# Residual rows kept in the output tensor, layer-two rows added by an accumulating DMA, and four PSUM banks for the T product

A Trainium2 kernel in raw Bass, reviewed for correctness before it was run.

## The reference

~~~python
import numpy as np
import jax
import jax.numpy as jnp
def _softmax(x, axis=-1):
    return jax.nn.softmax(x, axis=axis)
def _gelu(x):
    return jax.nn.gelu(x, approximate=True)
def _silu(x):
    return jax.nn.silu(x)
def _sigmoid(x):
    return jax.nn.sigmoid(x)
def _layernorm(x, axis=-1, eps=1e-5):
    m = jnp.mean(x, axis=axis, keepdims=True)
    v = jnp.var(x, axis=axis, keepdims=True)
    return (x - m) / jnp.sqrt(v + eps)
def _scatter_add(tgt, idx, src, axis=0):
    return tgt.at[idx].add(src)
def _segment_sum(src, seg, n):
    return jax.ops.segment_sum(src, seg, n)
kernel_name = 'mk_adj_preln_d2_adj_512_576a16'
def setup_inputs(seed: int = 0):
    np.random.seed(seed)
    _w = jnp.asarray
    def _rec_inputs():
        import jax
        import jax.numpy as jnp
        _gk = jax.random.key(seed)
        x = -0.0002928 + 1 * jax.random.normal(jax.random.fold_in(_gk, 1), (4096, 512), jnp.float32)
        _w = (1.0 + jnp.arange(4096, dtype=jnp.float32)) ** -0.5
        _w = _w / _w.mean()
        _pij = jnp.clip(0.00390625 * _w[:, None] * _w[None, :], 0.0, 1.0)
        _a = jax.random.uniform(jax.random.fold_in(_gk, 2), (4096, 4096)) < _pij
        _a = jnp.logical_or(_a, jnp.swapaxes(_a, -1, -2))
        _a = jnp.logical_or(_a, jnp.eye(4096, dtype=bool))
        _af = _a.astype(jnp.float32)
        _af = _af * jax.random.uniform(jax.random.fold_in(_gk, 3), (4096, 4096), jnp.float32, 0.05, 5.41998)
        adj = _af
        return x, adj
    x, adj = _rec_inputs()
    def _L0_gnn_setup():
        import jax, jax.numpy as jnp
        import numpy as np
        N = 8192
        DIM_IN = 512
        DIM_Q = 512
        DIM_K = 512
        key = jax.random.key(seed)
        ks = jax.random.split(key, 9)
        s = 0.02
        return {'x': jax.random.normal(ks[0], (N, DIM_IN), dtype=jnp.float32), 'adj_matrix': jax.random.normal(ks[1], (N, N), dtype=jnp.float32), 'spatial_matrix': jax.random.normal(ks[2], (N, N), dtype=jnp.float32), 'Wq': jax.random.normal(ks[3], (DIM_IN, DIM_Q), dtype=jnp.float32) * s, 'bq': jax.random.normal(ks[4], (DIM_Q,), dtype=jnp.float32) * s, 'Wk': jax.random.normal(ks[5], (DIM_IN, DIM_K), dtype=jnp.float32) * s, 'bk': jax.random.normal(ks[6], (DIM_K,), dtype=jnp.float32) * s, 'Wv': jax.random.normal(ks[7], (DIM_IN, DIM_K), dtype=jnp.float32) * s, 'bv': jax.random.normal(ks[8], (DIM_K,), dtype=jnp.float32) * s}
    _L0_gnn_all = _L0_gnn_setup()
    _L0_gnn_in = {k: v for k, v in _L0_gnn_all.items() if k in ('Wq', 'bq', 'Wk', 'bk', 'Wv', 'bv', )}
    del _L0_gnn_all
    def _L1_gnn_setup():
        import jax, jax.numpy as jnp
        import numpy as np
        NHEADS = 8
        OUT_FEATURES = 64
        ALPHA = 0.2
        NEG_INF = -10000000000.0
        key = jax.random.key(seed)
        k1, k2, k3, k4, k5 = jax.random.split(key, 5)
        n, in_f = (4096, 512)
        x = jax.random.normal(k1, (n, in_f), dtype=jnp.float32)
        adj = (jax.random.uniform(k2, (n, n)) < 0.01).astype(jnp.float32)
        weight = jax.random.normal(k3, (in_f, NHEADS * OUT_FEATURES), dtype=jnp.float32) * (1.0 / np.sqrt(in_f))
        linear_i = jax.random.normal(k4, (1, NHEADS, OUT_FEATURES), dtype=jnp.float32) * 0.1
        linear_j = jax.random.normal(k5, (1, NHEADS, OUT_FEATURES), dtype=jnp.float32) * 0.1
        return {'x': x, 'adj': adj, 'weight': weight, 'linear_i': linear_i, 'linear_j': linear_j}
    _L1_gnn_all = _L1_gnn_setup()
    _L1_gnn_in = {k: v for k, v in _L1_gnn_all.items() if k in ('weight', 'linear_i', 'linear_j', )}
    del _L1_gnn_all
    return {
        "x": x,
        "adj": adj,
        "L0_gnn_Wq": _L0_gnn_in["Wq"],
        "L0_gnn_bq": _L0_gnn_in["bq"],
        "L0_gnn_Wk": _L0_gnn_in["Wk"],
        "L0_gnn_bk": _L0_gnn_in["bk"],
        "L0_gnn_Wv": _L0_gnn_in["Wv"],
        "L0_gnn_bv": _L0_gnn_in["bv"],
        "L1_gnn_weight": _L1_gnn_in["weight"],
        "L1_gnn_linear_i": _L1_gnn_in["linear_i"],
        "L1_gnn_linear_j": _L1_gnn_in["linear_j"],
    }
def reference(x, adj, L0_gnn_Wq, L0_gnn_bq, L0_gnn_Wk, L0_gnn_bk, L0_gnn_Wv, L0_gnn_bv, L1_gnn_weight, L1_gnn_linear_i, L1_gnn_linear_j):
    import jax
    import jax.numpy as jnp
    def _L0_gnn_ref(x, adj_matrix, spatial_matrix, Wq, bq, Wk, bk, Wv, bv):
        import jax, jax.numpy as jnp
        import numpy as np
        N = 8192
        DIM_IN = 512
        DIM_Q = 512
        DIM_K = 512
        query = x @ Wq + bq
        key = x @ Wk + bk
        value = x @ Wv + bv
        scale = 1.0 / jnp.sqrt(jnp.asarray(query.shape[-1], dtype=query.dtype))
        a = query @ key.T * scale
        a = a + adj_matrix + spatial_matrix
        attn = jax.nn.softmax(a, axis=-1)
        return attn @ value
    def _L1_gnn_ref(x, adj, weight, linear_i, linear_j):
        import jax, jax.numpy as jnp
        import numpy as np
        NHEADS = 8
        OUT_FEATURES = 64
        ALPHA = 0.2
        NEG_INF = -10000000000.0
        n = x.shape[0]
        wh = (x @ weight).reshape(n, NHEADS, OUT_FEATURES)
        awh_i = (wh * linear_i).sum(axis=2)
        awh_j = (wh * linear_j).sum(axis=2)
        e = jax.nn.leaky_relu(awh_i[:, None, :] + awh_j[None, :, :], negative_slope=ALPHA)
        e = e + ((1.0 - adj) * NEG_INF)[:, :, None]
        a = jax.nn.softmax(e, axis=1)
        out = jnp.einsum('ijh,jhf->ihf', a, wh)
        return out.reshape(n, NHEADS * OUT_FEATURES)
    h = jnp.maximum(_layernorm(x, axis=-1), 0.0)
    x = x + _L0_gnn_ref(h, adj, adj, L0_gnn_Wq, L0_gnn_bq, L0_gnn_Wk, L0_gnn_bk, L0_gnn_Wv, L0_gnn_bv)
    h = jnp.maximum(_layernorm(x, axis=-1), 0.0)
    x = x + _L1_gnn_ref(h, adj, L1_gnn_weight, L1_gnn_linear_i, L1_gnn_linear_j)
    return x
_drawn_inputs = setup_inputs
def setup_inputs(seed=0):
    import zlib
    import numpy as np
    out = dict(_drawn_inputs(seed))
    spreads = {}
    factors = {'L0_gnn_Wq': 7.789,
     'L0_gnn_bq': 8.0,
     'L0_gnn_Wk': 7.742,
     'L0_gnn_bk': 8.0,
     'L0_gnn_bv': 3.063}
    for name, (base, spread) in spreads.items():
        noise = np.random.default_rng([zlib.crc32(name.encode()), seed]).standard_normal(out[name].shape)
        drawn = base * np.exp(spread * noise) if base else spread * noise
        out[name] = jnp.asarray(drawn.astype(out[name].dtype))
    for name, factor in factors.items():
        out[name] = (out[name] * factor).astype(out[name].dtype)
    return out
~~~

## The kernel before

This version passed the check below.

Parts that the change does not touch are left out, as marked.

~~~python
from contextlib import ExitStack
import concourse.bass as bass
from concourse import mybir
N, D, P = 4096, 512, 128
H, F = 8, 64
C = D // P
NT = N // P
BW = 512
NB = N // BW
Q = 4
NG = NT // Q
LAG = 2
SLOTS = 4
EPS = 1e-5
ALPHA = 0.2
BIG = 1e10
HALF = 0.5 / float(D) ** 0.5
G_UP = 1024.0
W_UP = 256.0
V_UP = 16.0
P_UP = 32768.0
class Count:
# ... lines 23 to 37 left out
        self.t, self.par, self.n = 2 * k + off, off % 2, k + off // 2
def build(nc, x, adj, wq, bq, wk, bk, wv, bv, w1, lin_i, lin_j, out):
    f32, f16 = mybir.dt.float32, mybir.dt.float16
    i32, u32 = mybir.dt.int32, mybir.dt.uint32
    ALU, ACT, AX = mybir.AluOpType, mybir.ActivationFunctionType, mybir.AxisListType
    RMAX = bass.bass_isa.ReduceOp.max
    ds = bass.ds
    tt_dram = nc.dram_tensor("tt_scratch", (NT, P, 2 * C * P), f16, kind="Internal").ap()
    aijt_dram = nc.dram_tensor("aijt_scratch", (2 * H, N), f32, kind="Internal").ap()
    x1_dram = nc.dram_tensor("x1_scratch", (N, D), f32, kind="Internal").ap()
    wh_dram = nc.dram_tensor("wh_scratch", (N, D), f32, kind="Internal").ap()
    with ExitStack() as ctx:
        def sb(name, shape, dt):
            return ctx.enter_context(nc.sbuf_tensor(name, shape, dt))
        def sem(name):
            return ctx.enter_context(nc.semaphore(name))
        ht = sb("ht", [P, 2, C, N], f16)
        v = sb("v", [P, 2, NT, D], f16)
        rows = sb("rows", [P, 2, N], f32)
# ... lines 57 to 61 left out
        xt = sb("xt", [P, 2, D], f32)
        x1 = sb("x1", [P, D], f32)
        whs = sb("whs", [P, D], f32)
        bvb = sb("bvb", [P, D], f32)
# ... lines 66 to 97 left out
        flag = sb("flag", [P, 1], i32)
        vraw = v[:, :, :, :].rearrange("p a b c -> p (a b c)").bitcast(f32)
        wraw = vraw[:, 0:4 * C * D].rearrange("p (m c n) -> p m c n", m=4, c=C)
        wt = vraw[:, 4 * C * D:6 * C * D].rearrange("p (m c n) -> p m c n", m=2, c=C)
        bkb = vraw[:, 6 * C * D:6 * C * D + C * P].rearrange("p (c n) -> p c n", c=C)
        linb = xt[:, :, :]
        w1lin = [vraw[:, 7 * C * D:8 * C * D].rearrange("p (c n) -> p c n", c=C), wraw[:, 1]]
        wvp = work[:, :].rearrange("p (a c n) -> p a c n", a=2, c=C)
        pt = work[:, :].rearrange("p (s a n) -> p s a n", s=SLOTS, a=2)
        split = gmat[:, :, :, :].rearrange("p a c n -> p (a c n)").rearrange("p (s a n) -> p s a n", s=SLOTS, a=2)
        pre = rows[:, :, :].rearrange("p a b -> p (a b)")
        xg = pre[:, 0:2 * Q * D].rearrange("p (s q n) -> p s q n", s=2, q=Q)
        hs = pre[:, 4096:4096 + Q * D].bitcast(f16).rearrange("p (q a n) -> p q a n", q=Q, a=2)
        tst = pre[:, 6144:8192].bitcast(f16).rearrange("p (q a c n) -> p q a c n", q=Q, a=2, c=C)
        y = h1s[:, :, :].rearrange("p a n -> p (a n)").bitcast(f32)
        ttmp = [x1[:, :], y]
        bq_row, bk_row = x1[:, :], y
        w2b = whs
        rtmp = h1t[:, :, :, :].rearrange("p a c n -> p (a c n)").bitcast(f32)
        x1all = ht[:, :, :, :].rearrange("p a c n -> p (a c n)").bitcast(f32)\
            .rearrange("p (t n) -> p t n", n=D)
        gath = vraw.rearrange("p (t n) -> p t n", n=D)
        bank = [ctx.enter_context(nc.psum_tensor(f"bank{i}", [P, BW], f32)) for i in range(8)]
        qk_ps, av_ps, wh_ps, aij_ps = bank[0:4], bank[4], bank[6], bank[7]
        wt_ps, g_ps, fold_ps, v_ps, t_ps = bank[2:8], bank[2:6], bank[6], bank[0:4], bank[6:8]
        big = ht[:, :, :, :].rearrange("p a c n -> p (a c n)").bitcast(f32)
        ajb = [big[:, 0:N], big[:, N:2 * N]]
        terms = [rows[:, 1], big[:, 2 * N:3 * N]]
        offs = rows[:, 0]
        ptf = work[:, :].bitcast(f32)[:, 0:2 * BW].rearrange("p (s n) -> p s n", s=2)
        aijt = big[:, 3 * N:3 * N + BW]
        x_rows = x.rearrange("(t p) d -> t p d", p=P)
        x_groups = x.rearrange("(g q p) d -> g p q d", q=Q, p=P)
        adj_rows = adj.rearrange("(t p) n -> t p n", p=P)
        x1_rows = x1_dram.rearrange("(t p) d -> t p d", p=P)
        wh_rows = wh_dram.rearrange("(t p) d -> t p d", p=P)
        out_rows = out.rearrange("(t p) d -> t p d", p=P)
        w_in = [sem(f"w{m}_in") for m in range(4)]
        b_rows_in, bkcol_in, lin_in, bv_in = sem("b_rows_in"), sem("bkcol_in"), sem("lin_in"), sem("bv_in")
        w1lin_ok, wij_ok = sem("w1lin_ok"), sem("wij_ok")
        ident_ok, consts_ok, ident_0, u_ok = sem("ident_ok"), sem("consts_ok"), sem("ident_0"), sem("u_ok")
        wt_mm, wt_act, wt_dve, bkb_ok = sem("wt_mm"), sem("wt_act"), sem("wt_dve"), sem("bkb_ok")
        g_mm, fold_mm, g_hi, g_lo, fold_ok = sem("g_mm"), sem("fold_mm"), sem("g_hi"), sem("g_lo"), sem("fold_ok")
        r_ok = sem("r_ok")
# ... lines 142 to 144 left out
        h_hi, h_lo = sem("h_hi"), sem("h_lo")
        ht_in = [sem(f"ht{q}_in") for q in range(Q)]
        v_mm, v_hi, v_lo = sem("v_mm"), sem("v_hi"), sem("v_lo")
        t_mm, t_tmp, t_hi, t_lo, t_out = sem("t_mm"), sem("t_tmp"), sem("t_hi"), sem("t_lo"), sem("t_out")
        adj_in = [[sem(f"adj{p}{g}_in") for g in range(NB)] for p in range(2)]
        tb_in = [sem("tb0_in"), sem("tb1_in")]
        x_in = [sem("x0_in"), sem("x1_in")]
        qk_done, s_done, shift_ok, exp_done = sem("qk_done"), sem("s_done"), sem("shift_ok"), sem("exp_done")
        p_hi, p_lo, av_done = sem("p_hi"), sem("p_lo"), sem("av_done")
        pt_in = [sem(f"pt{s}_in") for s in range(SLOTS)]
        xb_ok, x1_ok, x1_out = sem("xb_ok"), sem("x1_ok"), sem("x1_out")
        x1_stats, rstd1_ok, h1_ok = sem("x1_stats"), sem("rstd1_ok"), sem("h1_ok")
        h1_hi, h1_lo, h1t_in, wh_mm, wh_ok, wh_out, aij_ok = (
            sem("h1_hi"), sem("h1_lo"), sem("h1t_in"), sem("wh_mm"), sem("wh_ok"), sem("wh_out"), sem("aij_ok"))
        dve_step, pool_step = sem("dve_step"), sem("pool_step")
        dve_stood, pool_stood, sp_stood = sem("dve_stood"), sem("pool_stood"), sem("sp_stood")
        red_ok, redall_ok, flag_ok = sem("red_ok"), sem("redall_ok"), sem("flag_ok")
        x1all_in = [sem(f"x1all{g}_in") for g in range(NG)]
        gath_in = [sem(f"gath{g}_in") for g in range(NG)]
        sum_ok, out_out = sem("sum_ok"), sem("out_out")
        ajt_mm, ajt_ok, ajt_out = sem("ajt_mm"), sem("ajt_ok"), sem("ajt_out")
        gen_wh_in, gen_adj_in, gen_x1_in, gen_off = sem("gen_wh_in"), sem("gen_adj_in"), sem("gen_x1_in"), sem("gen_off")
        gen_aj_in = [sem("gen_aj0_in"), sem("gen_aj1_in")]
        gen_sum, gen_term, gen_shift, gen_exp = sem("gen_sum"), sem("gen_term"), sem("gen_shift"), sem("gen_exp")
        gen_tr, gen_pt, gen_av, gen_y, gen_out = sem("gen_tr"), sem("gen_pt"), sem("gen_av"), sem("gen_y"), sem("gen_out")
        gen_step = sem("gen_step")
        block = ctx.enter_context(nc.Block())
        def general(eng):
            eng.wait_ge(flag_ok, 1)
            return eng.value_load(flag[0:1, 0:1], min_val=0, max_val=1) > 0
        LOOPS = NT // 2 - 1
# ... lines 176 to 190 left out
        def _(sp):
# ... lines 192 to 238 left out
            for g in range(NG):
# ... lines 240 to 244 left out
                if g == NG - 3:
                    sp.wait_ge(xg_used, NT)
                    sp.wait_ge(wij_ok, 1)
                    load_row(0)
            sp.wait_ge(t_out, 16 * NG)
            for q in range(Q):
                sp.wait_ge(ht_in[q], 16 * NG)
            load_row(1)
            def transpose(ta, g):
                sp.wait_ge(p_lo, NB * ta.t + g + 1)
                sp.sem_inc(sp_stood, 1)
                if not (isinstance(ta.t, int) and ta.t == 0 and g < SLOTS):
                    sp.wait_ge(av_done, NB * ta.t + g + 1 - SLOTS)
                    sp.sem_inc(sp_stood, 1)
                sp.dma_start_transpose(pt[:, g % SLOTS].rearrange("p a (b n) -> p (a b) n", n=P),
                                       split[:, g % SLOTS].rearrange("p a n -> p (a n)"))\
                    .then_inc(pt_in[g % SLOTS], 16)
            def transpose_h1(tl):
                sp.wait_ge(h1_lo, tl.t + 1)
                sp.sem_inc(sp_stood, 1)
                if not (isinstance(tl.t, int) and tl.t == 0):
                    sp.wait_ge(wh_mm, tl.t)
                    sp.sem_inc(sp_stood, 1)
                sp.dma_start_transpose(h1t[:, :, :, :].rearrange("p a c n -> p (a c) n"),
                                       h1s[:, :, :].rearrange("p a n -> p (a n)")).then_inc(h1t_in, 16)
            def step(tq, ta, tl, last=False):
                more = tq is not None and not last
                for g in range(NB):
                    if ta is not None:
                        transpose(ta, g)
                    if ta is not None and more:
                        sp.dma_start(rows[:, ta.par, g * BW:(g + 1) * BW],
                                     adj_rows[ta.t + 2][:, g * BW:(g + 1) * BW]).then_inc(adj_in[ta.par][g], 16)
                    if tl is not None and g == 1:
                        sp.wait_ge(x1_ok, tl.t + 1)
                        sp.dma_start(x1_rows[tl.t], x1[:, :]).then_inc(x1_out, 16)
                    if tl is not None and g == 3:
                        transpose_h1(tl)
                        if tq is not None:
                            sp.dma_start(xt[:, tl.par], x_rows[tl.t + 2]).then_inc(x_in[tl.par], 16)
                    if tl is not None and g == 6:
                        sp.wait_ge(wh_ok, tl.t + 1)
                        sp.dma_start(wh_rows[tl.t], whs[:, :]).then_inc(wh_out, 16)
                if more:
                    sp.wait_ge(qk_done, NB * (tq.t + 1))
                    sp.dma_start(tb[:, tq.par].rearrange("p a c n -> p (a c n)"), tt_dram[tq.t + 2])\
                        .then_inc(tb_in[tq.par], 16)
# ... lines 292 to 296 left out
                step(Tile(k, 2), Tile(k, 1), Tile(k, 0))
                step(Tile(k, 3), Tile(k, 2), Tile(k, 1))
            tq, ta, tl = Tile(0, NT - 2), Tile(0, NT - 3), Tile(0, NT - 4)
            for g in range(NB):
                transpose(ta, g)
                sp.dma_start(rows[:, ta.par, g * BW:(g + 1) * BW],
                             adj_rows[ta.t + 2][:, g * BW:(g + 1) * BW]).then_inc(adj_in[ta.par][g], 16)
                if g == 1:
                    sp.wait_ge(x1_ok, tl.t + 1)
                    sp.dma_start(x1_rows[tl.t], x1[:, :]).then_inc(x1_out, 16)
                if g == 3:
                    transpose_h1(tl)
                    sp.dma_start(xt[:, tl.par], x_rows[tl.t + 2]).then_inc(x_in[tl.par], 16)
                if g == 6:
                    sp.wait_ge(wh_ok, tl.t + 1)
                    sp.dma_start(wh_rows[tl.t], whs[:, :]).then_inc(wh_out, 16)
            step(Tile(0, NT - 1), Tile(0, NT - 2), Tile(0, NT - 3), last=True)
            sp.wait_ge(qk_done, NB * NT)
            sp.wait_ge(x1_out, 16 * (NT - 2))
            for g in range(NG - 1):
                sp.dma_start(x1all[:, g * Q:(g + 1) * Q], x1_rows[g * Q:(g + 1) * Q].rearrange("t p n -> p t n"))\
                    .then_inc(x1all_in[g], 16)
            step(None, Tile(0, NT - 1), Tile(0, NT - 2))
            step(None, None, Tile(0, NT - 1))
            sp.wait_ge(x1_out, 16 * NT)
            sp.wait_ge(wh_out, 16 * NT)
            with sp.If(general(sp)):
                for g in range(NG - 1):
                    sp.wait_ge(x1all_in[g], 16)
                for b in range(C):
                    sp.wait_ge(ajt_ok, b + 1)
                    for n in range(NG):
                        t = NG * b + n
                        sp.dma_start(aijt_dram[:, t * P:(t + 1) * P],
                                     aijt[n * 2 * H:(n + 1) * 2 * H, b * P:(b + 1) * P]).then_inc(ajt_out, 16)
                sp.wait_ge(ajt_out, 16 * NT)
                sp.wait_ge(av_done, NB * NT)
                sp.dma_start(gath, wh_rows.rearrange("t p n -> p t n")).then_inc(gen_wh_in, 16)
                sp.wait_ge(p_lo, NB * NT)
                with sp.Fori(0, NT) as t:
                    sp.dma_start(offs, adj_rows[ds(t, 1)].rearrange("t p n -> p (t n)")).then_inc(gen_adj_in, 16)
                    sp.dma_start(x1[:, :], x1_rows[ds(t, 1)].rearrange("t p n -> p (t n)")).then_inc(gen_x1_in, 16)
                    for h in range(H):
                        if h >= 2:
                            sp.wait_ge(gen_sum, H * t + h - 1)
                        sp.dma_start(ajb[h % 2], aijt_dram[H + h:H + h + 1, :].rearrange("a n -> (a n)")
                                     .partition_broadcast(P)).then_inc(gen_aj_in[h % 2], 16)
                    sp.wait_ge(gen_y, H * t + H)
                    sp.dma_start(out_rows[ds(t, 1)].rearrange("t p n -> p (t n)"), y).then_inc(gen_out, 16)
                sp.wait_ge(gen_out, 16 * NT)
            with sp.Else():
                g = NG - 1
                sp.dma_start(x1all[:, g * Q:(g + 1) * Q], x1_rows[g * Q:(g + 1) * Q].rearrange("t p n -> p t n"))\
                    .then_inc(x1all_in[g], 16)
                for g in range(NG):
                    sp.wait_ge(sum_ok, g + 1)
                    sp.dma_start(out_rows[g * Q:(g + 1) * Q].rearrange("t p n -> p t n"),
                                 x1all[:, g * Q:(g + 1) * Q]).then_inc(out_out, 16)
                sp.wait_ge(out_out, 16 * NG)
        @block.gpsimd
        def _(pool):
            step_n = Count(pool_step)
            def settle():
                pool.wait_ge(pool_step, step_n.now())
            pool.memset(ident[:, :], 0.0).then_inc(ident_0, 1)
            pool.memset(mhalf[:, :], -0.5)
            pool.iota(block_base[:, :], pattern=[[BW, NB]], base=0, channel_multiplier=0,
                      allow_small_or_imprecise_dtypes=True).then_inc(consts_ok, 1)
            pool.wait_ge(ident_0, 1)
            pool.affine_select(out=ident[:, :], in_=ident[:, :], compare_op=ALU.not_equal, fill=1.0,
                               base=0, pattern=[[-1, P]], channel_multiplier=1).then_inc(ident_ok, 1)
            pool.wait_ge(consts_ok, 1)
            def rsqrt(n, stats_sem, value, done):
                pool.wait_ge(stats_sem, value)
                pool.sem_inc(pool_stood, 1)
                step_n.inc(nc.gpsimd.tensor_scalar(rstd[:, 0:n], mv[:, 0:n, 1], EPS, None, op0=ALU.add))
                settle()
                nc.gpsimd.tensor_tensor(rstd[:, 0:n], rstd[:, 0:n], mhalf[:, 0:n], ALU.pow).then_inc(done, 1)
            def t_low(g):
                for c in range(C):
                    pool.wait_ge(t_hi, 4 * g + c + 1)
                    nc.gpsimd.tensor_tensor(
                        tst[:, :, 1, c, :], ttmp[c % 2].rearrange("p (q n) -> p q n", q=Q),
                        tst[:, :, 0, c, :], ALU.subtract).then_inc(t_lo, 1)
            rsqrt(Q, x_stats, 1, rstd_ok)
            pool.wait_ge(w_in[3], 16)
            pool.wait_ge(lin_in, 16 * 2)
            nc.gpsimd.tensor_tensor(w1lin[0], wraw[:, 3], linb[:, 0].unsqueeze(1).broadcast_to([P, C, D]),
                                    ALU.mult).then_inc(w1lin_ok, 1)
            rsqrt(Q, x_stats, 2, rstd_ok)
            rsqrt(Q, x_stats, 3, rstd_ok)
            pool.wait_ge(u_ok, 1)
            nc.gpsimd.tensor_tensor(w1lin[1], wraw[:, 3], linb[:, 1].unsqueeze(1).broadcast_to([P, C, D]),
                                    ALU.mult).then_inc(w1lin_ok, 1)
            t_low(0)
            with pool.Fori(1, NG - 2) as g:
                step_n.enter(g - 1, 1)
                rsqrt(Q, x_stats, g + 3, rstd_ok)
                t_low(g)
            step_n.leave(NG - 3)
            t_low(NG - 2)
            t_low(NG - 1)
            def step(tq, ta, tl):
                if ta is None and tl is None:
                    pool.wait_ge(bv_in, 16)
                if ta is not None:
                    pool.wait_ge(x_in[ta.par], 16 * (ta.n + 1))
                    nc.gpsimd.tensor_tensor(xt[:, ta.par], xt[:, ta.par], bvb[:, :], ALU.add).then_inc(xb_ok, 1)
                if tl is not None:
                    rsqrt(1, x1_stats, tl.t + 1, rstd1_ok)
            main_phase(pool, step, (step_n,), (2,))
            pool.wait_ge(red_ok, 1)
            nc.gpsimd.partition_all_reduce(redall[:, :], red[:, :], P, RMAX).then_inc(redall_ok, 1)
            pool.wait_ge(wh_out, 16 * NT)
            with pool.If(general(pool)):
                pool.wait_ge(gen_out, 16 * NT)
            with pool.Else():
                pool.wait_ge(av_done, NB * NT)
                for t in range(NT):
                    pool.indirect_dma_start(out=gath[:, t], out_offset=None, in_=wh_dram[:, :],
                                            in_offset=bass.IndirectOffsetOnAxis(idx_all[:, t:t + 1], 0))\
                        .then_inc(gath_in[t // Q], 16)
        @block.scalar
        def _(act):
            for n in range(C + C // 2):
                act.wait_ge(wt_mm, n + 1)
                nc.scalar.activation(wt[:, n // C, n % C], wt_ps[n % 6][:, :], ACT.Copy).then_inc(wt_act, 1)
            def h_high(g, par, q):
                act.wait_ge(h_ok, Q * g + q + 1)
                if not (isinstance(g, int) and g == 0):
                    act.wait_ge(ht_in[q], 16 * g)
                nc.scalar.activation(hs[:, q, 0], xg[:, par, q], ACT.Relu).then_inc(h_hi, 1)
            def g_high(c):
                act.wait_ge(g_mm, c + 1)
                nc.scalar.activation(gmat[:, 0, c], g_ps[c][:, :], ACT.Copy, scale=HALF * G_UP).then_inc(g_hi, 1)
            def w_high(m, dst, done):
                act.wait_ge(w_in[m], 16)
                nc.scalar.activation(dst[:, 0], wraw[:, m], ACT.Copy, scale=W_UP).then_inc(done, 1)
            def group(g, par, more=True):
                for q in range(Q):
                    act.wait_ge(v_mm, Q * g + q + 1)
                    nc.scalar.activation(v[:, 0, ds(Q * g + q, 1), :].rearrange("p a n -> p (a n)"), v_ps[q][:, :],
                                         ACT.Copy, scale=V_UP / W_UP).then_inc(v_hi, 1)
                    if more and q < 2:
                        h_high(g + 2, par, q)
                for c in range(C):
                    act.wait_ge(t_tmp, C * g + c + 1)
                    if c == 0 and not (isinstance(g, int) and g == 0):
                        act.wait_ge(t_out, 16 * g)
# ... lines 446 to 494 left out
            with act.If(general(act)):
                def add(t, h):
                    act.wait_ge(gen_aj_in[h % 2], 16 * (H // 2 * t + h // 2 + 1))
                    if h >= 2:
                        act.wait_ge(gen_tr, NB * (H * t + h - 1))
                    nc.scalar.activation(terms[h % 2], ajb[h % 2], ACT.Identity,
                                         bias=aij[:, ds(t, 1), h:h + 1].rearrange("p a b -> p (a b)")).then_inc(gen_sum, 1)
                with act.Fori(0, NT) as t:
                    add(t, 0)
                    for h in range(H):
# ... lines 505 to 509 left out
                        for g in range(NB):
                            act.wait_ge(gen_tr, NB * (H * t + h) + g + 1)
                            if NB * h + g >= 2:
                                act.wait_ge(gen_av, NB * (H * t + h) + g - 1)
                            nc.scalar.activation(ptf[:, g % 2], bank[g % 4][:, :], ACT.Copy).then_inc(gen_pt, 1)
                    act.wait_ge(gen_av, NB * H * (t + 1))
        @block.vector
        def _(dve):
# ... lines 518 to 543 left out
            def r_of(g, par, q):
                if not (isinstance(g, int) and g == 0 and q == 0):
                    dve.wait_ge(xg_used, Q * g + q)
                nc.vector.scalar_tensor_tensor(rtmp, xg[:, par, q], 0.0, w2b[:, :], ALU.max, ALU.mult,
                                               accum_out=r_all[:, ds(Q * g + q, 1)]).then_inc(xg_used, 1)
            def v_low(g, q):
                dve.wait_ge(v_hi, 4 * g + q + 1)
                nc.vector.scalar_tensor_tensor(
                    v[:, 1, ds(4 * g + q, 1), :].rearrange("p a n -> p (a n)"), v_ps[q][:, :], V_UP / W_UP,
                    v[:, 0, ds(4 * g + q, 1), :].rearrange("p a n -> p (a n)"), ALU.mult, ALU.subtract).then_inc(v_lo, 1)
            def t_evict(g, c):
                dve.wait_ge(t_mm, C * g + c + 1)
                if not (isinstance(g, int) and g == 0 and c < 2):
                    dve.wait_ge(t_lo, C * g + c - 1)
                nc.vector.tensor_scalar(ttmp[c % 2], t_ps[c % 2][:, :], 1.0 / G_UP, u_half[:, c:c + 1],
                                        op0=ALU.mult, op1=ALU.add).then_inc(t_tmp, 1)
            def group(g, par, uses=None):
                if uses is not None:
                    stats_of(g + 2, par, uses)
                for q in range(Q):
                    v_low(g, q)
                    if uses is not None and q < 2:
                        ln_apply(g + 2, par, q)
                    if uses is not None and q == 1:
# ... lines 568 to 595 left out
            for c in range(C // 2, C):
                dve.wait_ge(wt_mm, C + c + 1)
                nc.vector.tensor_copy(wt[:, 1, c], wt_ps[(C + c) % 6][:, :]).then_inc(wt_dve, 1)
            stats_of(0, 0, 1)
            for q in range(Q):
# ... lines 601 to 603 left out
            dve.wait_ge(fold_mm, 1)
            nc.vector.tensor_scalar(w2b[:, :], fold_ps[:, :], HALF, None, op0=ALU.mult).then_inc(fold_ok, 1)
            dve.wait_ge(fold_ok, 1)
            for q in range(Q):
# ... lines 608 to 647 left out
            dve.wait_ge(xg_used, NT)
            nc.vector.tensor_scalar(r_all[:, :], r_all[:, :], c_half[:, 0:1], None, op0=ALU.add).then_inc(r_ok, 1)
            dve.wait_ge(r_ok, 1)
            def step(tq, ta, tl):
                if tl is not None:
# ... lines 653 to 658 left out
                    settle()
                    dve.wait_ge(av_done, NB * (tl.t + 1))
                    dve.wait_ge(xb_ok, tl.t + 1)
                    dve.wait_ge(x1_out, 16 * tl.t)
                    nc.vector.scalar_tensor_tensor(x1[:, :], av_ps[:, :], rinv[:, 0:1], xt[:, tl.par],
                                                   ALU.mult, ALU.add).then_inc(x1_ok, 1)
                    dve.wait_ge(x1_ok, tl.t + 1)
                    link(nc.vector.bn_stats(stats[:, 0], x1[:, :]))
# ... lines 667 to 669 left out
                for g in range(NB):
# ... lines 671 to 675 left out
                    if tq is not None:
# ... lines 677 to 682 left out
                        nc.vector.max_index(ci[:, g], cm[:, g], s)
                        dve.wait_ge(qk_done, NB * tq.t + g + 1)
                        nc.vector.scalar_tensor_tensor(s, qk_ps[g % 4][:, :], r_all[:, ds(tq.t, 1)], s,
                                                       ALU.add, ALU.add).then_inc(s_done, 1)
                        dve.wait_ge(s_done, NB * tq.t + g + 1)
                        link(nc.vector.reduce_max(bmax[:, g:g + 1], s, AX.X))
# ... lines 689 to 706 left out
                if tq is not None:
# ... lines 708 to 720 left out
                    settle()
                    link(nc.vector.tensor_copy(idx_all[:, ds(tq.t, 1)], idxf[:, :]))
            per_step = 4 + 2 * NB + 1 + 8
            main_phase(dve, step, (chain,), (2 * per_step,))
# ... lines 725 to 730 left out
            dve.wait_ge(redall_ok, 1)
            link(nc.vector.tensor_tensor(flagf[:, 0:1], redall[:, 1:2], redall[:, 2:3], ALU.add))
            settle()
            link(nc.vector.tensor_scalar(flagf[:, 0:1], flagf[:, 0:1], 4.0, 200.0, op0=ALU.mult, op1=ALU.add))
            settle()
            link(nc.vector.tensor_tensor(flagf[:, 1:2], flagf[:, 0:1], redall[:, 0:1], ALU.add))
            settle()
            nc.vector.tensor_scalar(flag[:, :], flagf[:, 1:2], 0.0, None, op0=ALU.is_gt).then_inc(flag_ok, 1)
            with dve.If(general(dve)):
                for b in range(C):
                    dve.wait_ge(ajt_mm, b + 1)
                    if b == 0:
                        for g in range(NG - 1):
                            dve.wait_ge(x1all_in[g], 16)
                    nc.vector.tensor_copy(aijt[:, b * P:(b + 1) * P], bank[b][:, 0:P]).then_inc(ajt_ok, 1)
                def front(t, h):
                    s = terms[h % 2]
                    dve.wait_ge(gen_sum, H * t + h + 1)
                    gen.inc(nc.vector.scalar_tensor_tensor(s, s, ALPHA, s, ALU.mult, ALU.max))
                    dve.wait_ge(gen_step, gen.now())
                    gen.inc(nc.vector.tensor_tensor(s, s, offs, ALU.add))
                    dve.wait_ge(gen_step, gen.now())
                    gen.inc(nc.vector.reduce_max(rmax[:, :], s, AX.X))
# ... lines 754 to 756 left out
                def back(t, h):
# ... lines 758 to 761 left out
                    o = slice(h * F, (h + 1) * F)
                    nc.vector.scalar_tensor_tensor(y[:, o], bank[4 + h % 2][:, 0:F], rinv[:, h % 2:h % 2 + 1], x1[:, o],
                                                   ALU.mult, ALU.add).then_inc(gen_y, 1)
                gen = Count(gen_step)
                with dve.Fori(0, NT) as t:
# ... lines 767 to 769 left out
                    dve.wait_ge(gen_step, gen.now())
                    dve.wait_ge(gen_x1_in, 16 * (t + 1))
                    for h in range(H):
                        front(t, h)
                        if h >= 1:
                            back(t, h - 1)
                    back(t, H - 1)
                    dve.wait_ge(gen_out, 16 * (t + 1))
                gen.leave(NT)
            with dve.Else():
                for g in range(NG):
                    dve.wait_ge(x1all_in[g], 16)
                    dve.wait_ge(gath_in[g], 16 * Q)
                    nc.vector.tensor_tensor(x1all[:, g * Q:(g + 1) * Q], x1all[:, g * Q:(g + 1) * Q],
                                            gath[:, g * Q:(g + 1) * Q], ALU.add).then_inc(sum_ok, 1)
        @block.tensor
        def _(pe):
            def split_mm(dst, parts, cs, first=True, last=True):
                for n, c in enumerate(cs):
                    (ah, al), (bh, bl) = parts(c)
                    for m, (a, b) in enumerate(((ah, bh), (ah, bl), (al, bh))):
                        ins = nc.tensor.matmul(dst, a, b, start=first and n == 0 and m == 0,
                                               stop=last and n == len(cs) - 1 and m == 2)
                return ins
            pe.wait_ge(ident_ok, 1)
            for m in range(2):
                pe.wait_ge(w_in[m], 16)
                for dq in range(C):
# ... lines 798 to 800 left out
                    for c in range(C):
                        ins = nc.tensor.transpose(wt_ps[n % 6][:, c * P:(c + 1) * P],
                                                  wraw[:, m, c, dq * P:(dq + 1) * P], ident[:, :])
                    ins.then_inc(wt_mm, 1)
# ... lines 805 to 810 left out
            for c in range(C):
                for dq in range(C):
                    ins = nc.tensor.matmul(g_ps[c][:, :], wt[:, 0, dq, c * P:(c + 1) * P], wt[:, 1, dq, :],
                                           start=dq == 0, stop=dq == C - 1)
                ins.then_inc(g_mm, 1)
            def group(g):
                for q in range(Q):
                    pe.wait_ge(ht_in[q], 16 * (g + 1))
                    if not (isinstance(g, int) and g == 0):
                        pe.wait_ge(v_lo, Q * g + q + 1 - Q)
                    elif q >= 2:
                        pe.wait_ge(g_lo, q - 1)
                    i = ds((Q * g + q) * P, P)
                    split_mm(v_ps[q][:, :],
                             lambda c: ((ht[:, 0, c, i], ht[:, 1, c, i]), (wvp[:, 0, c], wvp[:, 1, c])),
                             range(C)).then_inc(v_mm, 1)
                if isinstance(g, int) and g == 0:
                    pe.wait_ge(g_lo, C)
                    pe.wait_ge(fold_ok, 1)
                for c in range(C):
                    if not (isinstance(g, int) and g == 0 and c < 2):
                        pe.wait_ge(t_tmp, C * g + c - 1)
                    i = ds(g * BW, BW)
                    o = slice(c * P, (c + 1) * P)
                    split_mm(t_ps[c % 2][:, :],
                             lambda d: ((gmat[:, 0, d, o], gmat[:, 1, d, o]), (ht[:, 0, d, i], ht[:, 1, d, i])),
                             range(C)).then_inc(t_mm, 1)
            pe.wait_ge(wv_lo, 1)
            group(0)
            with pe.Fori(1, NG) as g:
                group(g)
            def step(tq, ta, tl):
                for g in range(NB):
                    if tq is not None:
                        if g == 0:
                            pe.wait_ge(tb_in[tq.par], 16 * (tq.n + 1))
                        if isinstance(tq.t, int) and tq.t == 0:
                            if g == 0:
                                pe.wait_ge(v_lo, NT)
                        if not (isinstance(tq.t, int) and tq.t == 0 and g < 4):
                            pe.wait_ge(s_done, NB * tq.t + g - 3)
                        j = slice(g * BW, (g + 1) * BW)
                        split_mm(qk_ps[g % 4][:, :],
                                 lambda c: ((tb[:, tq.par, 0, c], tb[:, tq.par, 1, c]), (ht[:, 0, c, j], ht[:, 1, c, j])),
                                 range(C)).then_inc(qk_done, 1)
                    if ta is not None:
                        if isinstance(ta.t, int) and ta.t == 0 and g == 0:
                            pe.wait_ge(t_tmp, NT)
                            pe.wait_ge(w1_lo, 1)
                            pe.wait_ge(wij_ok, 1)
# ... lines 861 to 874 left out
            def product(ta, g):
# ... lines 876 to 878 left out
                for b in range(BW // P):
                    j = g * (BW // P) + b
                    o = slice(b * P, (b + 1) * P)
                    ins = split_mm(av_ps[:, :],
                                   lambda c: ((pt[:, g % SLOTS, 0, o], pt[:, g % SLOTS, 1, o]), (v[:, 0, j], v[:, 1, j])),
                                   range(1), first=j == 0, last=j == NT - 1)
                ins.then_inc(av_done, 1)
            main_phase(pe, step)
            with pe.If(general(pe)):
# ... lines 888 to 891 left out
                for b in range(C):
                    nc.tensor.transpose(bank[b][:, 0:P], flat[:, b * P:(b + 1) * P], ident[:, :]).then_inc(ajt_mm, 1)
                pe.wait_ge(ajt_ok, C)
                pe.wait_ge(x1_ok, NT)
                pe.wait_ge(gen_wh_in, 16)
                with pe.Fori(0, NT) as t:
                    for h in range(H):
# ... lines 899 to 901 left out
                        for g in range(NB + 1):
                            if g < NB:
                                if NB * h + g >= 4:
                                    pe.wait_ge(gen_pt, NB * (H * t + h) + g - 3)
                                for b in range(BW // P):
                                    j = g * BW + b * P
                                    ins = nc.tensor.transpose(bank[g % 4][:, b * P:(b + 1) * P],
                                                              terms[h % 2][:, j:j + P], ident[:, :])
                                ins.then_inc(gen_tr, 1)
                            if g >= 1:
                                pe.wait_ge(gen_pt, NB * (H * t + h) + g)
                                for b in range(BW // P):
                                    j = (g - 1) * (BW // P) + b
                                    ins = nc.tensor.matmul(bank[4 + h % 2][:, 0:F], ptf[:, (g - 1) % 2, b * P:(b + 1) * P],
                                                           gath[:, j, h * F:(h + 1) * F], start=j == 0, stop=j == NT - 1)
                                ins.then_inc(gen_av, 1)
                    pe.wait_ge(gen_y, H * (t + 1))
_INS = ['x', 'adj', 'L0_gnn_Wq', 'L0_gnn_bq', 'L0_gnn_Wk', 'L0_gnn_bk', 'L0_gnn_Wv', 'L0_gnn_bv',
        'L1_gnn_weight', 'L1_gnn_linear_i', 'L1_gnn_linear_j']
_OUTS = [((N, D), 'float32')]
def kernel(**inputs):
    import numpy as _np
    import concourse.bacc as _bacc
    from concourse import mybir as _mybir
# ... lines 926 to 928 left out
    for name in _INS:
        a = _np.ascontiguousarray(inputs[name])
        arrays[f"in_{name}_dram"] = a
        args.append(nc.dram_tensor(f"in_{name}_dram", a.shape, _mybir.dt.from_np(a.dtype), kind="ExternalInput").ap())
    for i, (shape, dtype) in enumerate(_OUTS):
        dt = _mybir.dt.from_np(_np.dtype(dtype))
        args.append(nc.dram_tensor(f"out_{i}_dram", shape, dt, kind="ExternalOutput").ap())
# ... lines 936 to 939 left out
~~~

## The change

The first-layer result x1 is now stored straight into `out`. This removes the `x1_scratch` tensor, the reload of x1 into SBUF and the final VectorE add. In the usual branch GpSimd gathers the selected `wh` rows into the space of `ht` and adds them onto `out` with DMAs that carry `accum_op=ALU.add`, one group of four tiles behind the gathers. The T product of the set-up phase gets four PSUM banks in place of two, so that TensorE may run further ahead of VectorE's eviction.

~~~diff
--- before.py
+++ after.py
@@ -43,9 +43,8 @@
     RMAX = bass.bass_isa.ReduceOp.max
     ds = bass.ds
     tt_dram = nc.dram_tensor("tt_scratch", (NT, P, 2 * C * P), f16, kind="Internal").ap()
     aijt_dram = nc.dram_tensor("aijt_scratch", (2 * H, N), f32, kind="Internal").ap()
-    x1_dram = nc.dram_tensor("x1_scratch", (N, D), f32, kind="Internal").ap()
     wh_dram = nc.dram_tensor("wh_scratch", (N, D), f32, kind="Internal").ap()
     with ExitStack() as ctx:
         def sb(name, shape, dt):
             return ctx.enter_context(nc.sbuf_tensor(name, shape, dt))
@@ -113,14 +112,14 @@
         ttmp = [x1[:, :], y]
         bq_row, bk_row = x1[:, :], y
         w2b = whs
         rtmp = h1t[:, :, :, :].rearrange("p a c n -> p (a c n)").bitcast(f32)
-        x1all = ht[:, :, :, :].rearrange("p a c n -> p (a c n)").bitcast(f32)\
+        gath = ht[:, :, :, :].rearrange("p a c n -> p (a c n)").bitcast(f32)\
             .rearrange("p (t n) -> p t n", n=D)
-        gath = vraw.rearrange("p (t n) -> p t n", n=D)
+        wh_all = vraw.rearrange("p (t n) -> p t n", n=D)
         bank = [ctx.enter_context(nc.psum_tensor(f"bank{i}", [P, BW], f32)) for i in range(8)]
         qk_ps, av_ps, wh_ps, aij_ps = bank[0:4], bank[4], bank[6], bank[7]
-        wt_ps, g_ps, fold_ps, v_ps, t_ps = bank[2:8], bank[2:6], bank[6], bank[0:4], bank[6:8]
+        wt_ps, g_ps, fold_ps, v_ps, t_ps = bank[2:8], bank[2:6], bank[6], bank[0:4], bank[4:8]
         big = ht[:, :, :, :].rearrange("p a c n -> p (a c n)").bitcast(f32)
         ajb = [big[:, 0:N], big[:, N:2 * N]]
         terms = [rows[:, 1], big[:, 2 * N:3 * N]]
         offs = rows[:, 0]
@@ -128,9 +127,8 @@
         aijt = big[:, 3 * N:3 * N + BW]
         x_rows = x.rearrange("(t p) d -> t p d", p=P)
         x_groups = x.rearrange("(g q p) d -> g p q d", q=Q, p=P)
         adj_rows = adj.rearrange("(t p) n -> t p n", p=P)
-        x1_rows = x1_dram.rearrange("(t p) d -> t p d", p=P)
         wh_rows = wh_dram.rearrange("(t p) d -> t p d", p=P)
         out_rows = out.rearrange("(t p) d -> t p d", p=P)
         w_in = [sem(f"w{m}_in") for m in range(4)]
         b_rows_in, bkcol_in, lin_in, bv_in = sem("b_rows_in"), sem("bkcol_in"), sem("lin_in"), sem("bv_in")
@@ -158,11 +156,10 @@
             sem("h1_hi"), sem("h1_lo"), sem("h1t_in"), sem("wh_mm"), sem("wh_ok"), sem("wh_out"), sem("aij_ok"))
         dve_step, pool_step = sem("dve_step"), sem("pool_step")
         dve_stood, pool_stood, sp_stood = sem("dve_stood"), sem("pool_stood"), sem("sp_stood")
         red_ok, redall_ok, flag_ok = sem("red_ok"), sem("redall_ok"), sem("flag_ok")
-        x1all_in = [sem(f"x1all{g}_in") for g in range(NG)]
         gath_in = [sem(f"gath{g}_in") for g in range(NG)]
-        sum_ok, out_out = sem("sum_ok"), sem("out_out")
+        out_out = sem("out_out")
         ajt_mm, ajt_ok, ajt_out = sem("ajt_mm"), sem("ajt_ok"), sem("ajt_out")
         gen_wh_in, gen_adj_in, gen_x1_in, gen_off = sem("gen_wh_in"), sem("gen_adj_in"), sem("gen_x1_in"), sem("gen_off")
         gen_aj_in = [sem("gen_aj0_in"), sem("gen_aj1_in")]
         gen_sum, gen_term, gen_shift, gen_exp = sem("gen_sum"), sem("gen_term"), sem("gen_shift"), sem("gen_exp")
@@ -276,9 +273,9 @@
                         sp.dma_start(rows[:, ta.par, g * BW:(g + 1) * BW],
                                      adj_rows[ta.t + 2][:, g * BW:(g + 1) * BW]).then_inc(adj_in[ta.par][g], 16)
                     if tl is not None and g == 1:
                         sp.wait_ge(x1_ok, tl.t + 1)
-                        sp.dma_start(x1_rows[tl.t], x1[:, :]).then_inc(x1_out, 16)
+                        sp.dma_start(out_rows[tl.t], x1[:, :]).then_inc(x1_out, 16)
                     if tl is not None and g == 3:
                         transpose_h1(tl)
                         if tq is not None:
                             sp.dma_start(xt[:, tl.par], x_rows[tl.t + 2]).then_inc(x_in[tl.par], 16)
@@ -302,41 +299,34 @@
                 sp.dma_start(rows[:, ta.par, g * BW:(g + 1) * BW],
                              adj_rows[ta.t + 2][:, g * BW:(g + 1) * BW]).then_inc(adj_in[ta.par][g], 16)
                 if g == 1:
                     sp.wait_ge(x1_ok, tl.t + 1)
-                    sp.dma_start(x1_rows[tl.t], x1[:, :]).then_inc(x1_out, 16)
+                    sp.dma_start(out_rows[tl.t], x1[:, :]).then_inc(x1_out, 16)
                 if g == 3:
                     transpose_h1(tl)
                     sp.dma_start(xt[:, tl.par], x_rows[tl.t + 2]).then_inc(x_in[tl.par], 16)
                 if g == 6:
                     sp.wait_ge(wh_ok, tl.t + 1)
                     sp.dma_start(wh_rows[tl.t], whs[:, :]).then_inc(wh_out, 16)
             step(Tile(0, NT - 1), Tile(0, NT - 2), Tile(0, NT - 3), last=True)
-            sp.wait_ge(qk_done, NB * NT)
-            sp.wait_ge(x1_out, 16 * (NT - 2))
-            for g in range(NG - 1):
-                sp.dma_start(x1all[:, g * Q:(g + 1) * Q], x1_rows[g * Q:(g + 1) * Q].rearrange("t p n -> p t n"))\
-                    .then_inc(x1all_in[g], 16)
             step(None, Tile(0, NT - 1), Tile(0, NT - 2))
             step(None, None, Tile(0, NT - 1))
             sp.wait_ge(x1_out, 16 * NT)
             sp.wait_ge(wh_out, 16 * NT)
             with sp.If(general(sp)):
-                for g in range(NG - 1):
-                    sp.wait_ge(x1all_in[g], 16)
                 for b in range(C):
                     sp.wait_ge(ajt_ok, b + 1)
                     for n in range(NG):
                         t = NG * b + n
                         sp.dma_start(aijt_dram[:, t * P:(t + 1) * P],
                                      aijt[n * 2 * H:(n + 1) * 2 * H, b * P:(b + 1) * P]).then_inc(ajt_out, 16)
                 sp.wait_ge(ajt_out, 16 * NT)
                 sp.wait_ge(av_done, NB * NT)
-                sp.dma_start(gath, wh_rows.rearrange("t p n -> p t n")).then_inc(gen_wh_in, 16)
+                sp.dma_start(wh_all, wh_rows.rearrange("t p n -> p t n")).then_inc(gen_wh_in, 16)
                 sp.wait_ge(p_lo, NB * NT)
                 with sp.Fori(0, NT) as t:
                     sp.dma_start(offs, adj_rows[ds(t, 1)].rearrange("t p n -> p (t n)")).then_inc(gen_adj_in, 16)
-                    sp.dma_start(x1[:, :], x1_rows[ds(t, 1)].rearrange("t p n -> p (t n)")).then_inc(gen_x1_in, 16)
+                    sp.dma_start(x1[:, :], out_rows[ds(t, 1)].rearrange("t p n -> p (t n)")).then_inc(gen_x1_in, 16)
                     for h in range(H):
                         if h >= 2:
                             sp.wait_ge(gen_sum, H * t + h - 1)
                         sp.dma_start(ajb[h % 2], aijt_dram[H + h:H + h + 1, :].rearrange("a n -> (a n)")
@@ -344,15 +334,8 @@
                     sp.wait_ge(gen_y, H * t + H)
                     sp.dma_start(out_rows[ds(t, 1)].rearrange("t p n -> p (t n)"), y).then_inc(gen_out, 16)
                 sp.wait_ge(gen_out, 16 * NT)
             with sp.Else():
-                g = NG - 1
-                sp.dma_start(x1all[:, g * Q:(g + 1) * Q], x1_rows[g * Q:(g + 1) * Q].rearrange("t p n -> p t n"))\
-                    .then_inc(x1all_in[g], 16)
-                for g in range(NG):
-                    sp.wait_ge(sum_ok, g + 1)
-                    sp.dma_start(out_rows[g * Q:(g + 1) * Q].rearrange("t p n -> p t n"),
-                                 x1all[:, g * Q:(g + 1) * Q]).then_inc(out_out, 16)
                 sp.wait_ge(out_out, 16 * NG)
         @block.gpsimd
         def _(pool):
             step_n = Count(pool_step)
@@ -410,13 +393,21 @@
             pool.wait_ge(wh_out, 16 * NT)
             with pool.If(general(pool)):
                 pool.wait_ge(gen_out, 16 * NT)
             with pool.Else():
-                pool.wait_ge(av_done, NB * NT)
+                pool.wait_ge(qk_done, NB * NT)
+                pool.wait_ge(x1_out, 16 * NT)
+                def add_rows(g):
+                    pool.wait_ge(gath_in[g], 16 * Q)
+                    pool.dma_start(out_rows[g * Q:(g + 1) * Q].rearrange("t p n -> p t n"), gath[:, g * Q:(g + 1) * Q],
+                                   accum_op=ALU.add).then_inc(out_out, 16)
                 for t in range(NT):
                     pool.indirect_dma_start(out=gath[:, t], out_offset=None, in_=wh_dram[:, :],
                                             in_offset=bass.IndirectOffsetOnAxis(idx_all[:, t:t + 1], 0))\
                         .then_inc(gath_in[t // Q], 16)
+                    if t % Q == Q - 1 and t // Q >= 1:
+                        add_rows(t // Q - 1)
+                add_rows(NG - 1)
         @block.scalar
         def _(act):
             for n in range(C + C // 2):
                 act.wait_ge(wt_mm, n + 1)
@@ -554,9 +545,9 @@
             def t_evict(g, c):
                 dve.wait_ge(t_mm, C * g + c + 1)
                 if not (isinstance(g, int) and g == 0 and c < 2):
                     dve.wait_ge(t_lo, C * g + c - 1)
-                nc.vector.tensor_scalar(ttmp[c % 2], t_ps[c % 2][:, :], 1.0 / G_UP, u_half[:, c:c + 1],
+                nc.vector.tensor_scalar(ttmp[c % 2], t_ps[c][:, :], 1.0 / G_UP, u_half[:, c:c + 1],
                                         op0=ALU.mult, op1=ALU.add).then_inc(t_tmp, 1)
             def group(g, par, uses=None):
                 if uses is not None:
                     stats_of(g + 2, par, uses)
@@ -738,11 +729,8 @@
             nc.vector.tensor_scalar(flag[:, :], flagf[:, 1:2], 0.0, None, op0=ALU.is_gt).then_inc(flag_ok, 1)
             with dve.If(general(dve)):
                 for b in range(C):
                     dve.wait_ge(ajt_mm, b + 1)
-                    if b == 0:
-                        for g in range(NG - 1):
-                            dve.wait_ge(x1all_in[g], 16)
                     nc.vector.tensor_copy(aijt[:, b * P:(b + 1) * P], bank[b][:, 0:P]).then_inc(ajt_ok, 1)
                 def front(t, h):
                     s = terms[h % 2]
                     dve.wait_ge(gen_sum, H * t + h + 1)
@@ -776,13 +764,9 @@
                     back(t, H - 1)
                     dve.wait_ge(gen_out, 16 * (t + 1))
                 gen.leave(NT)
             with dve.Else():
-                for g in range(NG):
-                    dve.wait_ge(x1all_in[g], 16)
-                    dve.wait_ge(gath_in[g], 16 * Q)
-                    nc.vector.tensor_tensor(x1all[:, g * Q:(g + 1) * Q], x1all[:, g * Q:(g + 1) * Q],
-                                            gath[:, g * Q:(g + 1) * Q], ALU.add).then_inc(sum_ok, 1)
+                dve.wait_ge(out_out, 16 * NG)
         @block.tensor
         def _(pe):
             def split_mm(dst, parts, cs, first=True, last=True):
                 for n, c in enumerate(cs):
@@ -827,13 +811,13 @@
                 if isinstance(g, int) and g == 0:
                     pe.wait_ge(g_lo, C)
                     pe.wait_ge(fold_ok, 1)
                 for c in range(C):
-                    if not (isinstance(g, int) and g == 0 and c < 2):
-                        pe.wait_ge(t_tmp, C * g + c - 1)
+                    if not (isinstance(g, int) and g == 0):
+                        pe.wait_ge(t_tmp, C * g + c + 1 - C)
                     i = ds(g * BW, BW)
                     o = slice(c * P, (c + 1) * P)
-                    split_mm(t_ps[c % 2][:, :],
+                    split_mm(t_ps[c][:, :],
                              lambda d: ((gmat[:, 0, d, o], gmat[:, 1, d, o]), (ht[:, 0, d, i], ht[:, 1, d, i])),
                              range(C)).then_inc(t_mm, 1)
             pe.wait_ge(wv_lo, 1)
             group(0)
@@ -912,9 +896,9 @@
                                 pe.wait_ge(gen_pt, NB * (H * t + h) + g)
                                 for b in range(BW // P):
                                     j = (g - 1) * (BW // P) + b
                                     ins = nc.tensor.matmul(bank[4 + h % 2][:, 0:F], ptf[:, (g - 1) % 2, b * P:(b + 1) * P],
-                                                           gath[:, j, h * F:(h + 1) * F], start=j == 0, stop=j == NT - 1)
+                                                           wh_all[:, j, h * F:(h + 1) * F], start=j == 0, stop=j == NT - 1)
                                 ins.then_inc(gen_av, 1)
                     pe.wait_ge(gen_y, H * (t + 1))
 _INS = ['x', 'adj', 'L0_gnn_Wq', 'L0_gnn_bq', 'L0_gnn_Wk', 'L0_gnn_bk', 'L0_gnn_Wv', 'L0_gnn_bv',
         'L1_gnn_weight', 'L1_gnn_linear_i', 'L1_gnn_linear_j']
~~~

## The check

The check is the build for the chip, then a run in the instruction-level simulator with its race detector on. The run must end, and the outputs must be finite and agree with the reference within bounds. The ways it can end:

A. it passes
B. a data race: two accesses to the same memory (SBUF, PSUM or DRAM) that nothing orders, a PSUM bank conflict among them
C. a semaphore race: a wait that different increments can meet, or an increment or clear that is not ordered with a wait and can change what the wait sees
D. deadlock or hang: instructions wait on each other for ever, whether the build finds the cycle, the simulator stops, or the run times out
E. NaN or inf turns up in an output or on the way
F. wrong values: finite, but they differ from the reference by more than the check allows
G. a read of memory that was never written or still holds another tile's data, or an access out of bounds
H. the build refuses the kernel: no space, an operand or instruction that the hardware rules do not allow, or a check of the builder such as low-precision accumulation
I. the chip stops the program with an error

## The review, before the run

**`out`: x1 store, then accumulate (least trusted place).** SP writes `out_rows[tl.t]` once for each of 32 tiles, adding 16 to `x1_out` each time. An accumulating DMA reads and later writes its destination, so every store must have landed first. Pool does `pool.wait_ge(x1_out, 16 * NT)`, which is 512, the full total, so partial completions cannot satisfy it. The eight adds touch disjoint blocks of 512 rows, so adds in flight together do not overlap. Every row of `out` is written before it is accumulated.

**Legality of the add.** The Trainium skill's DMA page allows accumulation only from GpSimd, and `pool.dma_start` is that queue. Source and destination are both f32, with no cast and no PSUM operand. Both sides are [128, 4, 512], with partitions in dim 0 of `gath`. The remaining doubt is whether the builder accepts this form.

**`gath` in the space of `ht`.** `ht` is 2·4·4096 f16, or 16384 f32 per partition, which equals 32·512. The earlier readers are TensorE's V, T and QK matmuls. `pool.wait_ge(qk_done, NB * NT)` waits for 256, the last QK matmul, and TensorE completes in order. The transposes that wrote `ht` are ordered through TensorE's `ht_in` waits. The old `av_done` wait protected `v`, which this branch no longer overwrites.

**Gather against add.** Each `gath_in[g]` receives four gathers, 64 in all, and `add_rows` waits for `16 * Q` = 64. Calls come at t = 7, 11, …, 31 for groups 0 to 6, then `add_rows(NG - 1)`, so eight adds. `out_out` reaches 128, which SP and DVE wait for. `wh_dram` is covered by `wh_out, 16 * NT` ahead of the branch. `idx_all` is ordered as before.

**Waits removed from SP.** `qk_done` and `x1_out` there guarded only the prefetch into `x1all`. The last two steps use `p_lo`, `av_done`, `h1_lo`, `wh_mm`, `x1_ok` and `wh_ok`, all still present. DVE's `x1_out, 16 * tl.t` still protects the `x1` buffer, with one store in flight at a time.

**T banks 4–7, first use.** Banks 4 and 5 held `g_ps[2:4]`; `pe.wait_ge(g_lo, C)` comes before the T loop. Bank 6 held `fold_ps`, covered by `fold_ok`. Bank 7 last held a weight transpose, evicted before the G product reads `wt`; the old code reused bank 7 on the same footing. V stays in banks 0–3.

**T banks, reuse.** For g ≥ 1 TensorE waits for `t_tmp` ≥ 4g + c − 3, exactly the eviction of bank c in group g − 1. At g = 1, c = 0 that is 1. Both sides index `t_ps[c]`. The wait is weaker than the old one, so it adds no cycle. ACT and Pool work from `ttmp`, still guarded by `t_lo`.

**T banks into the main phase.** Bank 4 becomes `av_ps`. `pe.wait_ge(t_tmp, NT)` at the first `ta` tile waits for 32 = C·NG evictions. VectorE's program order behind `s_done` gives the same order again. Banks 6 and 7 become `wh_ps` and `aij_ps` later still.

**General branch.** `wh_all` takes the space of `v` after `av_done`. DVE writes `aijt` after `ajt_mm`, which follows every QK matmul. Each tile reads `out_rows` into `x1` before `gen_y` lets SP store `y` there.

**Numerics.** The sum is still one f32 addition of the same two terms.

No count or overlap is left open. The residue is builder or simulator treatment of the accumulating DMA, and lines not shown.

A 87%, B 4%, C 1%, D 2%, E 0.5%, F 1.5%, G 1%, H 2.5%, I 0.5%

Forecast: A

## The result

The version passed the check.

## Why

The check passed, so the change built, ended, raised no race and agreed with the reference. No earlier try or partial run is shown. The reasons below come from the code.

**Store of x1, then the add.** Both write `out`. Pool waits for `pool.wait_ge(x1_out, 16 * NT)` before its first gather, and 16·32 = 512 is the total of all 32 stores. Most of those stores are ordered a second way:
- Pool has already waited for `wh_out, 16 * NT`.
- SP issues the last `wh` store after its wait `x1_ok, tl.t + 1` for tile 31.
- VectorE wrote that x1 after `dve.wait_ge(x1_out, 16 * tl.t)`, which is 496.

In the code shown, only tile 31's store is left out by that chain. That store and the add of group 7 touch the same rows.

**`gath` over `ht`.** The readers that matter are the QK matmuls, and `pool.wait_ge(qk_done, NB * NT)` asks for all 256. The chain through `wh_out`, `x1_ok` and `av_done` points the same way, but TensorE's main loop is partly left out. Dropping Pool's own `av_done` wait is harmless, because this branch no longer writes the space of `v`.

**Gather, then add.** `add_rows` waits for `gath_in[g], 16 * Q`, which is 64, the sum of the four gathers of a group. A wait for 16 could be met while parts of those gathers were still in flight. Adds are issued after t = 7, 11, 15, 19, 23, 27 and 31 and once at the end, so eight adds bring `out_out` to 128. SP and VectorE both wait for `16 * NG` = 128.

**Four T banks.** The matmul and the eviction both use `t_ps[c]`. TensorE waits for `t_tmp, C * g + c + 1 - C`. At g = 1, c = 0 that is 1, the eviction of c = 0 in group 0. One less would be 0 and would let TensorE overwrite a bank not yet read. Leaving `c % 2` in `t_evict` would have read banks 4 and 5 for c = 2 and 3.

**First and last use of the new banks.** Banks 4 and 5 held `g_ps[2]` and `g_ps[3]`; `pe.wait_ge(g_lo, C)` precedes the first T matmul. Bank 4 becomes `av_ps` after `pe.wait_ge(t_tmp, NT)`, and 32 is all C·NG evictions.

**The general branch.** With the x1 prefetch gone, nothing shown writes `ht` between the set-up phase and this branch, so its `x1all_in` waits had nothing left to guard. Each trip reads `out_rows` into `x1` before `gen_y` lets SP store `y` over the same rows: VectorE waits for `gen_x1_in, 16 * (t + 1)` first.

**What is not settled.** `flag` picks one branch from the data, and no output shows which one was taken. The other branch, under these inputs, is not run. The pass shows that the builder accepts `accum_op=ALU.add` here; it exercises the ordering of the adds only if the Else branch was taken. No time is shown, so the gain from four banks is not known.

## On a chip

The Trainium skill's DMA page says that an accumulating DMA reads its destination and writes it later with nothing holding the bytes between, so a chip run rests on the `x1_out` wait and on the eight disjoint row blocks, both in the code. Nothing shown measures this kernel on a chip, neither its values nor its speed.

## The review in hindsight

The review was right. The deciding step was to treat the add as a read and write of `out` and to compare `pool.wait_ge(x1_out, 16 * NT)` with the full total: "which is 512, the full total", with the remark that partial completions cannot satisfy it. The second was to put a number into the bank wait: "At g = 1, c = 0 that is 1", which closes the reuse of the T banks.

It also asked what the waits removed from SP ahead of the branch and from Pool had guarded, and found that `av_done` on Pool had protected `v`, which the Else branch now leaves alone.

One omission is real but small. The review traced both branches and did not say that a single run takes only one of them, so a pass could not confirm both. It also credited `qk_done` as the guard of `ht` without noting the second chain through `wh_out`, which, as far as the code is shown, points the same way. Neither changes the forecast. One doubt it kept, whether the builder takes the accumulating DMA, could not be closed from the code and was settled by the build.

## What to carry to other kernels

When a plain store is followed by an accumulating DMA onto the same tensor, check that the issuing queue waits for the full completion total of every store, and that adds in flight together touch separate bytes; the Trainium skill's DMA page gives the reason. When a buffer moves to another buffer's space, list again who reads or writes the new space and who no longer touches the old one, and judge each added or removed wait by that list. When a ring of PSUM banks grows, check that writer and reader use the same index, that the reuse wait names the eviction one full ring back, and that the added banks are free of earlier and later owners.
